# Work moved between engines and phases around the layer boundaries: last weight split, first layer-1 transposes and clears, final store

A Trainium2 kernel in raw Bass, reviewed for correctness before it was run.

## The reference

~~~python
import numpy as np
import jax
import jax.numpy as jnp
def _softmax(x, axis=-1):
    return jax.nn.softmax(x, axis=axis)
def _gelu(x):
    return jax.nn.gelu(x, approximate=True)
def _silu(x):
    return jax.nn.silu(x)
def _sigmoid(x):
    return jax.nn.sigmoid(x)
def _layernorm(x, axis=-1, eps=1e-05):
    m = jnp.mean(x, axis=axis, keepdims=True)
    v = jnp.var(x, axis=axis, keepdims=True)
    return (x - m) / jnp.sqrt(v + eps)
def _scatter_add(tgt, idx, src, axis=0):
    return tgt.at[idx].add(src)
def _segment_sum(src, seg, n):
    return jax.ops.segment_sum(src, seg, n)
kernel_name = 'mk_gnn_preln_d2_gnn_r64_b1fb55'
def setup_inputs(seed: int=0):
    np.random.seed(seed)
    _w = jnp.asarray
    def _rec_inputs():
        import jax
        import jax.numpy as jnp
        _gk = jax.random.key(seed)
        x = -0.0002117 + 1 * jax.random.normal(jax.random.fold_in(_gk, 1), (10000, 512), jnp.float32)
        src = jax.random.randint(jax.random.fold_in(_gk, 2), (2500,), 0, 10000, jnp.int32)
        dst = jax.random.randint(jax.random.fold_in(_gk, 3), (2500,), 0, 10000, jnp.int32)
        _o = jnp.argsort(dst, stable=True)
        src = src[_o]
        dst = dst[_o]
        edge_type_3 = jax.random.randint(jax.random.fold_in(_gk, 12), (2500,), 0, 3, jnp.int32)
        return (x, src, dst, edge_type_3)
    x, src, dst, edge_type_3 = _rec_inputs()
    def _L0_gnn_setup():
        import jax, jax.numpy as jnp
        import numpy as np
        N_NODES = 50000
        N_EDGES = 156000
        D_IN = 512
        D_OUT = 512
        NUM_RELATIONS = 3
        EPS = 0.0
        key = jax.random.key(seed)
        ks = jax.random.split(key, 10)
        s = 1.0 / np.sqrt(D_IN)
        so = 1.0 / np.sqrt(D_OUT)
        return {'x': jax.random.normal(ks[0], (N_NODES, D_IN), dtype=jnp.float32), 'edge_index': jax.random.randint(ks[1], (2, N_EDGES), 0, N_NODES, dtype=jnp.int64), 'edge_type': jax.random.randint(ks[2], (N_EDGES,), 0, NUM_RELATIONS, dtype=jnp.int64), 'W_self': jax.random.uniform(ks[3], (D_IN, D_OUT), jnp.float32, -s, s), 'b_self': jax.random.uniform(ks[4], (D_OUT,), jnp.float32, -s, s), 'W1': jax.random.uniform(ks[5], (NUM_RELATIONS, D_IN, D_OUT), jnp.float32, -s, s), 'b1': jax.random.uniform(ks[6], (NUM_RELATIONS, D_OUT), jnp.float32, -s, s), 'W2': jax.random.uniform(ks[7], (NUM_RELATIONS, D_OUT, D_OUT), jnp.float32, -so, so), 'b2': jax.random.uniform(ks[8], (NUM_RELATIONS, D_OUT), jnp.float32, -so, so)}
    _L0_gnn_all = _L0_gnn_setup()
    _L0_gnn_in = {k: v for k, v in _L0_gnn_all.items() if k in ('W_self', 'b_self', 'W1', 'b1', 'W2', 'b2')}
    del _L0_gnn_all
    def _L1_gnn_setup():
        import jax, jax.numpy as jnp
        import numpy as np
        N_NODES = 100000
        N_EDGES = 12500
        DIM = 512
        key = jax.random.key(seed)
        k1, k2, k3, k4 = jax.random.split(key, 4)
        scale = 1.0 / np.sqrt(DIM)
        embedding = jax.random.normal(k1, (N_NODES, DIM), dtype=jnp.float32)
        edge_index = jax.random.randint(k2, (2, N_EDGES), 0, N_NODES, dtype=jnp.int64)
        W_gcn = jax.random.normal(k3, (DIM, DIM), dtype=jnp.float32) * scale
        b_gcn = jnp.zeros((DIM,), dtype=jnp.float32)
        W_dense = jax.random.normal(k4, (DIM, DIM), dtype=jnp.float32) * scale
        b_dense = jnp.zeros((DIM,), dtype=jnp.float32)
        return {'embedding': embedding, 'edge_index': edge_index, 'W_gcn': W_gcn, 'b_gcn': b_gcn, 'W_dense': W_dense, 'b_dense': b_dense}
    _L1_gnn_all = _L1_gnn_setup()
    _L1_gnn_in = {k: v for k, v in _L1_gnn_all.items() if k in ('W_gcn', 'b_gcn', 'W_dense', 'b_dense')}
    del _L1_gnn_all
    return {'x': x, 'src': src, 'dst': dst, 'edge_type_3': edge_type_3, 'L0_gnn_W_self': _L0_gnn_in['W_self'], 'L0_gnn_b_self': _L0_gnn_in['b_self'], 'L0_gnn_W1': _L0_gnn_in['W1'], 'L0_gnn_b1': _L0_gnn_in['b1'], 'L0_gnn_W2': _L0_gnn_in['W2'], 'L0_gnn_b2': _L0_gnn_in['b2'], 'L1_gnn_W_gcn': _L1_gnn_in['W_gcn'], 'L1_gnn_b_gcn': _L1_gnn_in['b_gcn'], 'L1_gnn_W_dense': _L1_gnn_in['W_dense'], 'L1_gnn_b_dense': _L1_gnn_in['b_dense']}
def reference(x, src, dst, edge_type_3, L0_gnn_W_self, L0_gnn_b_self, L0_gnn_W1, L0_gnn_b1, L0_gnn_W2, L0_gnn_b2, L1_gnn_W_gcn, L1_gnn_b_gcn, L1_gnn_W_dense, L1_gnn_b_dense):
    import jax
    import jax.numpy as jnp
    def _L0_gnn_ref(x, edge_index, edge_type, W_self, b_self, W1, b1, W2, b2):
        import jax, jax.numpy as jnp
        import numpy as np
        N_NODES = 50000
        N_EDGES = 156000
        D_IN = 512
        D_OUT = 512
        NUM_RELATIONS = 3
        EPS = 0.0
        n_nodes = x.shape[0]
        src, dst = (edge_index[0], edge_index[1])
        x_src = x[src]
        out = x @ W_self + b_self
        for r in range(NUM_RELATIONS):
            mask = (edge_type == r).astype(x.dtype)[:, None]
            agg = jax.ops.segment_sum(x_src * mask, dst, num_segments=n_nodes)
            h = (1.0 + EPS) * x + agg
            h = jnp.maximum(h @ W1[r] + b1[r], 0.0) @ W2[r] + b2[r]
            out = out + h
        return out
    def _L1_gnn_ref(embedding, edge_index, W_gcn, b_gcn, W_dense, b_dense):
        import jax, jax.numpy as jnp
        import numpy as np
        N_NODES = 100000
        N_EDGES = 12500
        DIM = 512
        N = embedding.shape[0]
        loop = jnp.arange(N, dtype=edge_index.dtype)
        src = jnp.concatenate([edge_index[0], loop])
        dst = jnp.concatenate([edge_index[1], loop])
        deg = jax.ops.segment_sum(jnp.ones_like(dst, dtype=embedding.dtype), dst, num_segments=N)
        dinv = jnp.where(deg > 0, jax.lax.rsqrt(deg), 0.0)
        norm = dinv[src] * dinv[dst]
        h = embedding @ W_gcn
        msg = h[src] * norm[:, None]
        agg = jax.ops.segment_sum(msg, dst, num_segments=N) + b_gcn
        return agg @ W_dense + b_dense
    edge_index = jnp.stack([src, dst])
    h = jnp.maximum(_layernorm(x, axis=-1), 0.0)
    x = x + _L0_gnn_ref(h, edge_index, edge_type_3, L0_gnn_W_self, L0_gnn_b_self, L0_gnn_W1, L0_gnn_b1, L0_gnn_W2, L0_gnn_b2)
    h = jnp.maximum(_layernorm(x, axis=-1), 0.0)
    x = x + _L1_gnn_ref(h, edge_index, L1_gnn_W_gcn, L1_gnn_b_gcn, L1_gnn_W_dense, L1_gnn_b_dense)
    return x
_drawn_inputs = setup_inputs
def setup_inputs(seed=0):
    import zlib
    import numpy as np
    out = dict(_drawn_inputs(seed))
    spreads = {'L1_gnn_b_gcn': (0.0, 0.1), 'L1_gnn_b_dense': (0.0, 0.1)}
    factors = {'L0_gnn_b1': 3.463}
    for name, (base, spread) in spreads.items():
        noise = np.random.default_rng([zlib.crc32(name.encode()), seed]).standard_normal(out[name].shape)
        drawn = base * np.exp(spread * noise) if base else spread * noise
        out[name] = jnp.asarray(drawn.astype(out[name].dtype))
    for name, factor in factors.items():
        out[name] = (out[name] * factor).astype(out[name].dtype)
    return out
~~~

## The kernel before

This version passed the check below.

Parts that the change does not touch are left out, as marked.

~~~python
from contextlib import ExitStack
import concourse.bass as bass
from concourse import mybir
def build_program(nc, x, src, dst, edge_type, w_self, b_self, w1, b1, w2, b2, w_gcn, b_gcn, w_dense, b_dense, out):
    F32, F32R, BF16, I32 = mybir.dt.float32, mybir.dt.float32r, mybir.dt.bfloat16, mybir.dt.int32
    ALU, ACT, AX = mybir.AluOpType, mybir.ActivationFunctionType, mybir.AxisListType
    N, D = x.shape
    E = src.shape[0]
    R = w1.shape[0]
    P, J = 125, 4
    BN = P * J
    NB = N // BN
    KC = D // 128
    W = NB * R
    EJ = E // P
    SLOTS = 64
    MAXR = -(-E // SLOTS)
    XW = D + 4
    DINV, SCALE, SHIFT = D, D + 1, D + 2
    EPS = 1e-5
    ROUND = 12582912.0
    ABSENT = 20000.0
    STEPS = R * KC
    assert NB * BN == N and KC * 128 == D and EJ * P == E
    PARTS = ((0, 112), (112, P))
    x_blocks = x.rearrange("(b p j) d -> b p j d", p=P, j=J)
    out_blocks = out.rearrange("(b p j) d -> b p j d", p=P, j=J)
    mid = nc.dram_tensor("mid", [N, XW], F32, kind="Internal").ap()
    mid_blocks = mid.rearrange("(b p j) d -> b p j d", p=P, j=J)
    fused_dram = nc.dram_tensor("fused_w", [128, KC * D], F32, kind="Internal").ap()
    bias2_dram = nc.dram_tensor("bias2", [128, D], F32, kind="Internal").ap()
    slots_dram = nc.dram_tensor("slots", [MAXR, 128, 2, W], I32, kind="Internal").ap()
# ... lines 33 to 39 left out
    with ExitStack() as ctx:
        def sb(name, shape, dt=F32, into=ctx):
            return into.enter_context(nc.sbuf_tensor(name, shape, dt))
        def sem(name):
            return ctx.enter_context(nc.semaphore(name))
# ... lines 45 to 63 left out
        class Rows:
            LINKS = 6
# ... lines 66 to 122 left out
        class Nodes:
            LINKS = 7
# ... lines 125 to 170 left out
        class Rounds:
# ... lines 172 to 209 left out
            def on_scalar(self, act, rounds, w, banks, hi):
                def body(n, k):
                    self.rows.on_scalar(act, n)
                    for c in range(KC):
                        act.wait_ge(self.added, KC * n + c + 1)
                        act.activation(hi[:, c, :], banks[c % len(banks)][:, 0:BN], ACT.Copy).then_inc(self.high, 1)
                self.each(act, rounds, w, body)
            def on_tensor(self, pe, rounds, w, banks):
                def body(n, k):
                    pe.wait_ge(self.rows.ready, n + 1)
                    for c in range(KC):
                        if c >= len(banks):
                            pe.wait_ge(self.done, KC * n + c + 1 - len(banks) + 1)
                        pe.matmul(banks[c % len(banks)][:, 0:BN], self.rows.xr[:, c * 128:(c + 1) * 128],
                                  self.rows.select[:, :], start=True, stop=True).then_inc(self.summed, 1)
# ... lines 225 to 230 left out
        with prep:
# ... lines 232 to 256 left out
            with psum:
                def pb(name, shape):
                    return psum.enter_context(nc.psum_tensor(name, shape, F32))
# ... lines 260 to 267 left out
                ON_POOL = range(0, 5)
# ... lines 269 to 281 left out
                bias_up, bias2_up, bias2_copied = sem("bias_up"), sem("bias2_up"), sem("bias2_copied")
                def low_part(engine, i):
                    _, whole, hi, lo = weights[i]
                    engine.wait_ge(w_high, i + 1)
                    engine.tensor_tensor(lo, whole, hi.bitcast(F32), ALU.subtract)
                with nc.Block() as block:
                    @block.sync
                    def _(sp):
                        for i, a in enumerate((dst, edge_type, src)):
                            sp.dma_start(ints[:, i, :], a.rearrange("(p i) -> p i", p=P)).then_inc(edges_in, 16)
                        sp.dma_start(gcn[:, :, :], w_gcn.rearrange("(k p) n -> p k n", p=128)).then_inc(gcn_in, 16)
                        sp.dma_start(dense[:, :, :], w_dense.rearrange("(k p) n -> p k n", p=128))\
                            .then_inc(dense_in, 16)
                        for p0, p1 in PARTS:
                            sp.dma_start(h[p0:p1, :, :], x_blocks[0, p0:p1, :, :]).then_inc(x_in, 16)
                        for i, (w, whole, _, _) in enumerate(weights):
                            sp.dma_start(whole, w.rearrange("(k p) n -> p k n", p=128)).then_inc(w_in[i], 16)
                        sp.wait_ge(fused_copied, KC)
                        sp.dma_start(fused_dram, gcn[:, :, :].rearrange("p k n -> p (k n)")).then_inc(fused_out, 16)
                        sp.wait_ge(bias2_copied, 1)
                        sp.dma_start(bias2_dram, bias2[:, :]).then_inc(fused_out, 16)
                        sp.wait_ge(fused_out, 32)
                    @block.gpsimd
                    def _(pool):
# ... lines 306 to 333 left out
                    def _(act):
                        act.dma_start(b1_rows[:, :], b1.rearrange("r (m p) -> (r m) p", p=128)).then_inc(bias_in, 16)
                        act.dma_start(bg_rows[:, :], b_gcn.rearrange("(m p) -> m p", p=128)).then_inc(bias_in, 16)
                        act.dma_start(bias_rows[0:1, :], b_self[None, :]).then_inc(bias_in, 16)
                        act.dma_start(bias_rows[1:R + 1, :], b2).then_inc(bias_in, 16)
                        act.dma_start(dense_row[:, :], b_dense[None, :]).then_inc(bias_in, 16)
                        def high(i):
                            _, whole, hi, _ = weights[i]
                            act.wait_ge(w_in[i], 16)
                            act.activation(hi, whole, ACT.Copy).then_inc(w_high, 1)
                        def fused(m):
                            act.wait_ge(fused_up, m + 1)
                            act.activation(gcn[:, m, :], p_fuse[m % 2][:, :], ACT.Copy).then_inc(fused_copied, 1)
                        for k in range(KC):
                            act.wait_ge(gt_up, k + 1)
                            act.activation(gcn_t[:, k, :], p_fuse[k % 2][:, :], ACT.Copy).then_inc(gt_copied, 1)
                        fused(0)
                        high(0)
# ... lines 352 to 365 left out
                    def _(dve):
# ... lines 367 to 427 left out
                                inner = Chain(dve, slots_out, 4 * k).link
                                table(k, inner)
                                inner(dve.tensor_scalar(rank[:, :], rank[:, :], float(SLOTS), None, ALU.add))
                                choose()
                                dve.wait_ge(tables_free, k + 1)
                        one_hot(hot_p, iota_p, P, prt)
                        one_hot(hot_q, iota_q, NB * J, qidx).then_inc(hots_ready, 1)
                        dve.wait_ge(x_in, 32)
                        nodes.on_vector(dve, 0, h)
                        table(rounds, Chain(dve, slots_out, 4 * rounds).link)
                        dve.wait_ge(deg_up, 1)
                        dve.tensor_scalar(deg[:, :], p_deg[0:P, 0:NB * J], 1.0, None, ALU.add).then_inc(deg_ready, 1)
                        dve.wait_ge(cols_up, 1)
                        dve.tensor_copy(b1_col[:, :], p_cols[:, 0:STEPS])
                        dve.tensor_copy(bg_col[:, :], p_cols[:, 16:16 + KC]).then_inc(cols_copied, 1)
                        dve.wait_ge(bias_up, 1)
                        dve.tensor_copy(bias[:, :], p_count[:, :])
                        low_part(dve, 5)
                        dve.wait_ge(root_ready, 1)
                        link(dve.reciprocal(dinv[:, :], root[:, :]))
                        link(dve.tensor_tensor(y2[:, :], dinv[:, :], dinv[:, :], ALU.mult))
                        link(dve.tensor_tensor(y2[:, :], y2[:, :], deg[:, :], ALU.mult))
                        link(dve.tensor_scalar(y2[:, :], y2[:, :], -0.5, 1.5, ALU.mult, ALU.add))
                        link(dve.tensor_tensor(dinv[:, :], dinv[:, :], y2[:, :], ALU.mult))
                        low_part(dve, 6)
                        dve.wait_ge(bias2_up, 1)
                        dve.tensor_copy(bias2[:, :], p_fuse[2][:, :]).then_inc(bias2_copied, 1)
                    @block.tensor
                    def _(pe):
                        def fuse(m):
                            pe.wait_ge(gt_copied, KC)
                            if m >= 2:
                                pe.wait_ge(fused_copied, m - 1)
                            for k in range(KC):
                                mm = pe.matmul(p_fuse[m % 2][:, :], gcn_t[:, k, m * 128:(m + 1) * 128], dense[:, k, :],
                                               start=(k == 0), stop=(k == KC - 1))
                            mm.then_inc(fused_up, 1)
                        pe.wait_ge(consts, 1)
                        pe.wait_ge(gcn_in, 16)
                        for k in range(KC):
                            if k >= 2:
                                pe.wait_ge(gt_copied, k - 1)
                            for m in range(KC):
                                mm = pe.transpose(p_fuse[k % 2][:, m * 128:(m + 1) * 128],
                                                  gcn[:, m, k * 128:(k + 1) * 128], ident[:, :])
                            mm.then_inc(gt_up, 1)
# ... lines 474 to 479 left out
                        for m in range(KC - 1):
                            fuse(m)
                        pe.wait_ge(bias_in, 16 * 5)
                        pe.transpose(p_cols[:, 0:STEPS], b1_rows[:, :], ident[0:STEPS, 0:STEPS])
                        pe.transpose(p_cols[:, 16:16 + KC], bg_rows[:, :], ident[0:KC, 0:KC]).then_inc(cols_up, 1)
# ... lines 485 to 505 left out
                        pe.matmul(p_fuse[2][:, :], ones[0:1, :], dense_row[:, :], start=False, stop=True)\
                            .then_inc(bias2_up, 1)
        with layer0:
            res = sb("res0", [P, J, XW], F32, layer0)
# ... lines 510 to 518 left out
            out_bank = [layer0.enter_context(nc.psum_tensor(f"out_bank{j}", [128, 512], F32)) for j in range(J)]
            hid_bank = [layer0.enter_context(nc.psum_tensor(f"hid_bank{i}", [128, 512], F32)) for i in range(2)]
            sum_bank = [layer0.enter_context(nc.psum_tensor(f"sum_bank{i}", [128, 512], F32)) for i in range(2)]
# ... lines 522 to 531 left out
            with nc.Block() as block:
                @block.sync
                def _(sp):
                    def load(to, b, signal):
                        for p0, p1 in PARTS:
                            sp.dma_start(to[p0:p1, :, 0:D], x_blocks[b, p0:p1, :, :]).then_inc(signal, 16)
                    def store(b):
                        sp.wait_ge(outs.norm_ready, b + 1)
                        for p0, p1 in PARTS:
                            sp.dma_start(mid_blocks[b, p0:p1, :, :], res[p0:p1, :, :]).then_inc(stored, 16)
                        sp.wait_ge(stored, 32 * (b + 1))
                    sp.wait_ge(cleared, 1)
                    load(res, 0, res_in)
                    with sp.Fori(0, NB - 1) as b:
                        sp.wait_ge(t_done, 2 * (b + 1))
                        load(h, b + 1, x_in)
                        store(b)
                        load(res, b + 1, res_in)
                    sp.wait_ge(t_done, 2 * NB)
                    sp.dma_start(h_wide[:, :, :].rearrange("p k n -> p (k n)"), fused_dram).then_inc(fused_in, 16)
                    store(NB - 1)
                @block.gpsimd
                def _(pool):
                    rounds = load_rounds(pool)
                    last_row = pool.to_reg(N - 1)
                    pool.memset(rows.x[:, :], 0.0).then_inc(indexed, 1)
                    pool.memset(res[:, :, D:XW], 0.0).then_inc(cleared, 1)
                    def gather(w):
                        pool.wait_ge(rows.ready, w + 1)
                        pool.wait_ge(more.done, KC * (rounds * w) + 1)
                        pool.wait_ge(indexed, w + 1)
                        pool.sem_inc(gathers, 1)
# ... lines 564 to 569 left out
                    def residual(b):
                        pool.wait_ge(res_in, 32 * (b + 1))
                        pool.tensor_tensor(res[:, :, 0:D], res[:, :, 0:D],
                                           bias[0:P, :].unsqueeze(1).to_broadcast([P, J, D]), ALU.add)
                        pool.tensor_copy(res[:, :, DINV], dinv[:, bass.ds(J * b, J)]).then_inc(biased, 1)
                    gather(0)
                    gather(1)
# ... lines 577 to 584 left out
                def _(act):
                    rounds = load_rounds(act)
                    def transposed(b, half, free):
                        for c in (2 * half, 2 * half + 1):
                            act.wait_ge(t_done, 2 * b + half + 1)
                            act.wait_ge(agg_added, KC * R * b)
                            act.activation(ht[:, c, :], sum_bank[c % 2][:, 0:BN], ACT.Copy).then_inc(t_copied, 1)
                        if free:
                            act.wait_ge(*free)
                        for c in (2 * half, 2 * half + 1):
                            act.wait_ge(t_copied, KC * b + 2 * half + 2)
                            act.activation(g_hi[1][:, c, :], ht[:, c, :], ACT.Copy).then_inc(self_high, 1)
                    def summed(w, r, half, free):
                        if free:
                            act.wait_ge(*free)
                        for c in (2 * half, 2 * half + 1):
                            act.wait_ge(agg_added, KC * w + c + 1)
                            act.activation(g_hi[r][:, c, :], sum_bank[c % 2][:, 0:BN], ACT.Copy).then_inc(g_high, 1)
                    def hidden(b, s):
                        n = STEPS * b + s
# ... lines 605 to 665 left out
                def _(dve):
# ... lines 667 to 675 left out
                    def summed(w, r, half):
                        for c in (2 * half, 2 * half + 1):
                            bank = sum_bank[c % 2][:, 0:BN]
                            dve.wait_ge(agg_done, 2 * w + half + 1)
                            dve.tensor_tensor(bank, bank, ht[:, c, :], ALU.add).then_inc(agg_added, 1)
                        for c in (2 * half, 2 * half + 1):
                            dve.wait_ge(g_high, KC * w + c + 1)
# ... lines 683 to 689 left out
                    def evacuate(b):
                        dve.wait_ge(biased, b + 1)
                        for j in range(J):
                            dve.wait_ge(c_done, J * (STEPS * b + STEPS + 1) + j + 1)
                            dve.tensor_tensor(res[:, j, 0:D], res[:, j, 0:D], out_bank[j][0:P, :], ALU.add)\
                                .then_inc(evacuated, 1)
                    def stats(w):
                        dve.wait_ge(agg_done, 2 * w)
                        rows.stats_on_vector(dve, w, slot_col[:, bass.ds(w, 1)])
                    def body(b, more_blocks):
# ... lines 700 to 702 left out
                        summed(R * b + 1, 1, 1)
                        more.on_vector(dve, rounds, R * b + 1, sum_bank, g_hi[1], g_lo[1])
                        stats(R * b + 2)
                        hidden(b, 3)
# ... lines 707 to 710 left out
                        summed(R * b + 2, 2, 1)
                        more.on_vector(dve, rounds, R * b + 2, sum_bank, g_hi[2], g_lo[2])
                        hidden(b, 6)
                        if more_blocks:
# ... lines 715 to 728 left out
                        hidden(b, 10)
                        if more_blocks:
                            summed(R * (b + 1), 0, 0)
                        hidden(b, 11)
                        if more_blocks:
                            summed(R * (b + 1), 0, 1)
                            more.on_vector(dve, rounds, R * (b + 1), sum_bank, g_hi[0], g_lo[0])
                        evacuate(b)
                        dve.wait_ge(evacuated, J * (b + 1) + J)
                        outs.on_vector(dve, b, res)
                        if more_blocks:
                            hidden(b + 1, 0)
                            stats(R * (b + 1) + 1)
                            rows.split_on_vector(dve, R * (b + 1) + 1)
                    for ready in (rows.ready, more.done):
                        dve.sem_inc(ready, 1)
                    dve.sem_inc(evacuated, J)
                    dve.sem_inc(hid_ready, 2)
                    transposed(0, 0)
                    transposed(0, 1)
                    stats(0)
                    rows.split_on_vector(dve, 0)
                    summed(0, 0, 0)
                    summed(0, 0, 1)
                    more.on_vector(dve, rounds, 0, sum_bank, g_hi[0], g_lo[0])
                    hidden(0, 0)
                    stats(1)
                    rows.split_on_vector(dve, 1)
                    with dve.Fori(0, NB - 1) as b:
                        body(b, True)
                    body(NB - 1, False)
                @block.tensor
                def _(pe):
                    rounds = load_rounds(pe)
                    def transpose(b, half):
                        pe.wait_ge(nodes.ready, J * (b + 1))
                        if half:
                            pe.wait_ge(t_copied, KC * b + 2)
                        else:
                            pe.wait_ge(g_ready, KC * R * b)
                        for c in (2 * half, 2 * half + 1):
                            for j in range(J):
                                mm = pe.transpose(sum_bank[c % 2][:, j * P:(j + 1) * P],
                                                  h[:, j, c * 128:(c + 1) * 128], ident[0:P, 0:P])
                        mm.then_inc(t_done, 1)
                    def aggregate(w, half, banks_free):
                        pe.wait_ge(rows.ready, w + 2)
                        pe.wait_ge(*banks_free)
                        for c in (2 * half, 2 * half + 1):
                            mm = pe.matmul(sum_bank[c % 2][:, 0:BN], rows.xr[:, c * 128:(c + 1) * 128],
                                           rows.select[:, :], start=True, stop=True)
                        mm.then_inc(agg_done, 1)
# ... lines 781 to 792 left out
                    def own(b, nodes_of=range(J)):
                        pe.wait_ge(self_ready, KC * (b + 1))
                        for j in nodes_of:
                            pe.wait_ge(evacuated, J * b + j + 1)
                            for k in range(KC):
                                mm = split_product(pe, out_bank[j][0:P, :],
# ... lines 799 to 813 left out
                    def body(b, more_blocks):
# ... lines 815 to 842 left out
                        if more_blocks:
                            aggregate(w + 3, 0, (t_copied, KC * (b + 2)))
                        first(b, 11)
                        second(b, 10)
                        if more_blocks:
                            aggregate(w + 3, 1, (g_ready, KC * (w + 3) + 2))
                            more.on_tensor(pe, rounds, w + 3, sum_bank)
                        second(b, 11)
                        if more_blocks:
# ... lines 852 to 856 left out
                    own(0, (0, 1))
                    aggregate(0, 0, (t_copied, KC))
                    own(0, (2,))
                    aggregate(0, 1, (g_ready, 2))
                    own(0, (3,))
                    more.on_tensor(pe, rounds, 0, sum_bank)
                    first(0, 0)
                    with pe.Fori(0, NB - 1) as b:
                        body(b, True)
                    body(NB - 1, False)
        layer1 = ExitStack()
        with layer1:
            RES, TURN, TILES = 4, 4, 2 * R
            h = sb("h1", [P, J, D], F32, layer1)
            res = [sb(f"res1_{i}", [P, J, XW], F32, layer1) for i in range(RES)]
            ht = sb("ht1", [128, KC, BN], F32, layer1)
            g_hi = [sb(f"u_hi{i}", [128, KC, BN], F32R, layer1) for i in range(2)]
            g_lo = [sb(f"u_lo{i}", [128, KC, BN], F32R, layer1) for i in range(2)]
            index = [sb(f"index1_{i}", [128, 1], I32, layer1) for i in range(TILES)]
            rows = [Rows(f"rows1_{i}", layer1, False) for i in range(TILES)]
            more = Rounds("more1", layer1, mid, Rows("more_rows1", layer1, False))
            out_bank = [layer1.enter_context(nc.psum_tensor(f"y_bank{j}", [128, 512], F32)) for j in range(J)]
            sum_bank = [layer1.enter_context(nc.psum_tensor(f"u_bank{c}", [128, 512], F32)) for c in range(KC)]
            bias_in, cleared = sem("bias_in1"), sem("cleared1")
            res_in = [sem(f"mid_in{i}") for i in range(RES)]
            stored = [sem(f"out_stored{i}") for i in range(RES)]
            indexed, gathers = sem("indexed1"), sem("gathers1")
            rows_used = sem("rows_used1")
            h_ready, t_done, t_copied = sem("h_ready1"), sem("t_done1"), sem("t_copied1")
            agg_added, g_high, g_ready = sem("agg_added1"), sem("g_high1"), sem("g_ready1")
            out_done, evacuated, biased = sem("out_done1"), sem("evacuated1"), sem("biased1")
            def tile_of(r, turn, place):
                return rows[R * (place % 2) + r], TURN // 2 * turn + place // 2
            def turns(engine, body):
                with engine.Fori(0, NB // TURN - 1) as t:
                    for i in range(TURN):
                        body(TURN * t + i, t, i, NB)
                for i in range(TURN):
                    body(NB - TURN + i, NB // TURN - 1, i, TURN - i)
            with nc.Block() as block:
                @block.sync
                def _(sp):
                    def load(b, slot):
                        for p0, p1 in PARTS:
                            sp.dma_start(res[slot][p0:p1, :, :], mid_blocks[b, p0:p1, :, :]).then_inc(res_in[slot], 16)
                    def body(b, turn, i, left):
                        sp.wait_ge(evacuated, J * (b + 1) + J)
                        for p0, p1 in PARTS:
                            sp.dma_start(out_blocks[b, p0:p1, :, :], res[i][p0:p1, :, 0:D]).then_inc(stored[i], 16)
                        sp.wait_ge(stored[i], 32 * (turn + 1))
                        if left > RES:
                            load(b + RES, i)
                    load(0, 0)
                    sp.dma_start(bias[:, :], bias2_dram).then_inc(bias_in, 16)
                    sp.wait_ge(rows[R - 1].gathered, 16)
                    for i in range(1, RES):
                        load(i, i)
                    turns(sp, body)
                @block.gpsimd
                def _(pool):
                    rounds = load_rounds(pool)
                    last_row = pool.to_reg(N - 1)
                    def gather(b, place):
                        for r in range(R):
                            w, tile = R * b + r, R * (place % 2) + r
                            pool.wait_ge(rows_used, w + 1)
                            pool.tensor_copy(index[tile][:, :], slot_src[:, bass.ds(w, 1)]).then_inc(indexed, 1)
                            pool.wait_ge(indexed, w + 1)
                            pool.sem_inc(gathers, 1)
                            pool.indirect_dma_start(rows[tile].x[:, :], None, mid,
                                                    bass.IndirectOffsetOnAxis(index[tile][:, :], 0),
                                                    bounds_check=last_row, oob_is_err=False)\
                                .then_inc(rows[tile].gathered, 16)
                    def add_bias(b, place):
                        pool.wait_ge(h_ready, J * (b + 1))
                        to = res[place % RES]
                        pool.tensor_tensor(to[:, :, 0:D], to[:, :, 0:D],
                                           bias[0:P, :].unsqueeze(1).to_broadcast([P, J, D]), ALU.add)\
                            .then_inc(biased, 1)
                    def body(b, turn, i, left):
                        if left > 2:
                            gather(b + 2, i + 2)
                        if left > 1:
                            add_bias(b + 1, i + 1)
                            for r in range(R):
                                more.on_gpsimd(pool, rounds, R * (b + 1) + r, (g_ready, KC * (b + 2)), last_row)
                    pool.wait_ge(cleared, R)
                    gather(0, 0)
                    pool.wait_ge(cleared, TILES + 1)
                    gather(1, 1)
                    pool.wait_ge(bias_in, 16)
                    add_bias(0, 0)
                    for r in range(R):
                        more.on_gpsimd(pool, rounds, r, (g_ready, KC), last_row)
                    turns(pool, body)
                @block.scalar
                def _(act):
                    rounds = load_rounds(act)
                    def own(b, turn, place):
                        slot = place % RES
                        act.wait_ge(res_in[slot], 32 * (turn + place // RES + 1))
                        for j in range(J):
                            act.activation(h[:, j, :], res[slot][:, j, 0:D], ACT.Relu,
                                           bias=res[slot][:, j, SHIFT:SHIFT + 1],
                                           scale=res[slot][:, j, SCALE:SCALE + 1]).then_inc(h_ready, 1)
                    def split(turn, place):
                        for r in range(R):
                            tile, n = tile_of(r, turn, place)
                            tile.on_scalar(act, n)
                    def transposed(b):
                        for c in range(KC):
                            act.wait_ge(t_done, KC * b + c + 1)
                            act.activation(ht[:, c, :], sum_bank[c][:, 0:BN], ACT.Copy).then_inc(t_copied, 1)
                    def summed(b, place):
                        for c in range(KC):
                            act.wait_ge(agg_added, KC * b + c + 1)
                            act.activation(g_hi[place % 2][:, c, :], sum_bank[c][:, 0:BN], ACT.Copy).then_inc(g_high, 1)
                        for r in range(R):
                            more.on_scalar(act, rounds, R * b + r, sum_bank, g_hi[place % 2])
                    def body(b, turn, i, left):
                        if left > 1:
                            act.wait_ge(out_done, J * b + 1)
                            summed(b + 1, i + 1)
                        if left > 2:
                            split(turn, i + 2)
                            transposed(b + 2)
                        if left > 3:
                            own(b + 3, turn, i + 3)
                    own(0, 0, 0)
                    transposed(0)
                    split(0, 0)
                    own(1, 0, 1)
                    split(0, 1)
                    summed(0, 0)
                    transposed(1)
                    own(2, 0, 2)
                    turns(act, body)
                @block.vector
                def _(dve):
                    rounds = load_rounds(dve)
                    def split(b, turn, place):
                        for r in range(R):
                            tile, n = tile_of(r, turn, place)
                            dve.wait_ge(rows_used, R * b + r + 1)
                            tile.on_vector(dve, n, slot_col[:, bass.ds(R * b + r, 1)])
                    def summed(b, place):
                        hi, lo = g_hi[place % 2], g_lo[place % 2]
                        dve.wait_ge(rows_used, R * (b + 1) + TILES)
                        for c in range(KC):
                            bank = sum_bank[c][:, 0:BN]
                            dve.tensor_tensor(bank, bank, ht[:, c, :], ALU.add).then_inc(agg_added, 1)
                        for c in range(KC):
                            dve.wait_ge(g_high, KC * b + c + 1)
                            dve.tensor_tensor(lo[:, c, :], sum_bank[c][:, 0:BN], hi[:, c, :].bitcast(F32),
                                              ALU.subtract).then_inc(g_ready, 1)
                        for r in range(R):
                            more.on_vector(dve, rounds, R * b + r, sum_bank, hi, lo)
                    def evacuate(b, i):
                        dve.wait_ge(biased, b + 1)
                        for j in range(J):
                            dve.wait_ge(out_done, J * b + j + 2)
                            dve.scalar_tensor_tensor(res[i][:, j, 0:D], out_bank[j][0:P, :], res[i][:, j, DINV:DINV + 1],
                                                     res[i][:, j, 0:D], ALU.mult, ALU.add).then_inc(evacuated, 1)
                    def body(b, turn, i, left):
                        if left > 1:
                            summed(b + 1, i + 1)
                        if left > 2:
                            split(b + 2, turn, i + 2)
                        evacuate(b, i)
                    for tile in (*rows, more.rows):
                        dve.memset(tile.x[:, :], 0.0).then_inc(cleared, 1)
                    dve.sem_inc(evacuated, J)
                    dve.sem_inc(more.done, 1)
                    split(0, 0, 0)
                    summed(0, 0)
                    split(1, 0, 1)
                    turns(dve, body)
                @block.tensor
                def _(pe):
                    rounds = load_rounds(pe)
                    def transpose(b, first=False):
                        pe.wait_ge(h_ready, J * (b + 1))
                        for c in range(KC):
                            if not first:
                                pe.wait_ge(g_ready, KC * (b - 1) + c + 1)
                            for j in range(J):
                                mm = pe.transpose(sum_bank[c][:, j * P:(j + 1) * P],
                                                  h[:, j, c * 128:(c + 1) * 128], ident[0:P, 0:P])
                            mm.then_inc(t_done, 1)
                    def aggregate(b, turn, place):
                        for r in range(R):
                            tile, n = tile_of(r, turn, place)
                            pe.wait_ge(tile.ready, n + 1)
                            for c in range(KC):
                                if r == 0:
                                    pe.wait_ge(t_copied, KC * b + c + 1)
                                mm = pe.matmul(sum_bank[c][:, 0:BN], tile.xr[:, c * 128:(c + 1) * 128],
                                               tile.select[:, :], start=(r == 0), stop=(r == R - 1))
                            mm.then_inc(rows_used, 1)
                        for r in range(R):
                            more.on_tensor(pe, rounds, R * b + r, sum_bank)
                    def multiply(b, i, j):
                        pe.wait_ge(evacuated, J * b + j + 1)
                        for k in range(KC):
                            mm = split_product(pe, out_bank[j][0:P, :],
# ... lines 1062 to 1064 left out
                        mm.then_inc(out_done, 1)
                    def body(b, turn, i, left):
                        if left > 1:
                            aggregate(b + 1, turn, i + 1)
                        pe.wait_ge(g_ready, KC * (b + 1))
                        for j in range(J - 1):
                            multiply(b, i, j)
                        if left > 2:
                            transpose(b + 2)
                        multiply(b, i, J - 1)
                    pe.sem_inc(rows_used, TILES)
                    pe.sem_inc(out_done, 1)
                    transpose(0, True)
# ... lines 1078 to 1080 left out
_INS = ['x', 'src', 'dst', 'edge_type_3', 'L0_gnn_W_self', 'L0_gnn_b_self', 'L0_gnn_W1', 'L0_gnn_b1',
        'L0_gnn_W2', 'L0_gnn_b2', 'L1_gnn_W_gcn', 'L1_gnn_b_gcn', 'L1_gnn_W_dense', 'L1_gnn_b_dense']
def kernel(**inputs):
# ... lines 1084 to 1088 left out
    args = [nc.dram_tensor(name, a.shape, mybir.dt.from_np(a.dtype), kind="ExternalInput").ap()
            for name, a in arrays.items()]
    out = nc.dram_tensor("out", arrays["in_x"].shape, mybir.dt.float32, kind="ExternalOutput").ap()
# ... lines 1092 to 1094 left out
~~~

## The change

The change shortens the serial stretches at the start of each layer and at the end of the kernel. The last weight's low part moves out of the preparation block into the opening of layer 0's vector stream, and the fused bias is copied out sooner. In layer 1 the Pool engine clears the first gather tile so that gathering can begin early. The Vector engine evacuates block 0's transposes, which lets the Scalar engine go straight to the gathered rows and the next block. The last output block is stored one `j` slice at a time as each is evacuated.

~~~diff
--- before.py
+++ after.py
@@ -442,17 +442,16 @@
                         dve.tensor_copy(bg_col[:, :], p_cols[:, 16:16 + KC]).then_inc(cols_copied, 1)
                         dve.wait_ge(bias_up, 1)
                         dve.tensor_copy(bias[:, :], p_count[:, :])
                         low_part(dve, 5)
+                        dve.wait_ge(bias2_up, 1)
+                        dve.tensor_copy(bias2[:, :], p_fuse[2][:, :]).then_inc(bias2_copied, 1)
                         dve.wait_ge(root_ready, 1)
                         link(dve.reciprocal(dinv[:, :], root[:, :]))
                         link(dve.tensor_tensor(y2[:, :], dinv[:, :], dinv[:, :], ALU.mult))
                         link(dve.tensor_tensor(y2[:, :], y2[:, :], deg[:, :], ALU.mult))
                         link(dve.tensor_scalar(y2[:, :], y2[:, :], -0.5, 1.5, ALU.mult, ALU.add))
                         link(dve.tensor_tensor(dinv[:, :], dinv[:, :], y2[:, :], ALU.mult))
-                        low_part(dve, 6)
-                        dve.wait_ge(bias2_up, 1)
-                        dve.tensor_copy(bias2[:, :], p_fuse[2][:, :]).then_inc(bias2_copied, 1)
                     @block.tensor
                     def _(pe):
                         def fuse(m):
                             pe.wait_ge(gt_copied, KC)
@@ -743,8 +742,9 @@
                     for ready in (rows.ready, more.done):
                         dve.sem_inc(ready, 1)
                     dve.sem_inc(evacuated, J)
                     dve.sem_inc(hid_ready, 2)
+                    low_part(dve, len(weights) - 1)
                     transposed(0, 0)
                     transposed(0, 1)
                     stats(0)
                     rows.split_on_vector(dve, 0)
@@ -876,9 +876,9 @@
             rows = [Rows(f"rows1_{i}", layer1, False) for i in range(TILES)]
             more = Rounds("more1", layer1, mid, Rows("more_rows1", layer1, False))
             out_bank = [layer1.enter_context(nc.psum_tensor(f"y_bank{j}", [128, 512], F32)) for j in range(J)]
             sum_bank = [layer1.enter_context(nc.psum_tensor(f"u_bank{c}", [128, 512], F32)) for c in range(KC)]
-            bias_in, cleared = sem("bias_in1"), sem("cleared1")
+            bias_in, cleared, cleared_first = sem("bias_in1"), sem("cleared1"), sem("cleared_first")
             res_in = [sem(f"mid_in{i}") for i in range(RES)]
             stored = [sem(f"out_stored{i}") for i in range(RES)]
             indexed, gathers = sem("indexed1"), sem("gathers1")
             rows_used = sem("rows_used1")
@@ -899,8 +899,16 @@
                     def load(b, slot):
                         for p0, p1 in PARTS:
                             sp.dma_start(res[slot][p0:p1, :, :], mid_blocks[b, p0:p1, :, :]).then_inc(res_in[slot], 16)
                     def body(b, turn, i, left):
+                        if left == 1:
+                            for j in range(J):
+                                sp.wait_ge(evacuated, J * b + J + j + 1)
+                                for p0, p1 in PARTS:
+                                    sp.dma_start(out_blocks[b, p0:p1, j, :], res[i][p0:p1, j, 0:D])\
+                                        .then_inc(stored[i], 16)
+                            sp.wait_ge(stored[i], 32 * (turn + J))
+                            return
                         sp.wait_ge(evacuated, J * (b + 1) + J)
                         for p0, p1 in PARTS:
                             sp.dma_start(out_blocks[b, p0:p1, :, :], res[i][p0:p1, :, 0:D]).then_inc(stored[i], 16)
                         sp.wait_ge(stored[i], 32 * (turn + 1))
@@ -939,11 +947,13 @@
                         if left > 1:
                             add_bias(b + 1, i + 1)
                             for r in range(R):
                                 more.on_gpsimd(pool, rounds, R * (b + 1) + r, (g_ready, KC * (b + 2)), last_row)
-                    pool.wait_ge(cleared, R)
+                    pool.memset(rows[0].x[:, :], 0.0).then_inc(cleared_first, 1)
+                    pool.wait_ge(cleared_first, 1)
+                    pool.wait_ge(cleared, R - 1)
                     gather(0, 0)
-                    pool.wait_ge(cleared, TILES + 1)
+                    pool.wait_ge(cleared, TILES)
                     gather(1, 1)
                     pool.wait_ge(bias_in, 16)
                     add_bias(0, 0)
                     for r in range(R):
@@ -982,14 +992,13 @@
                             transposed(b + 2)
                         if left > 3:
                             own(b + 3, turn, i + 3)
                     own(0, 0, 0)
-                    transposed(0)
                     split(0, 0)
                     own(1, 0, 1)
-                    split(0, 1)
                     summed(0, 0)
                     transposed(1)
+                    split(0, 1)
                     own(2, 0, 2)
                     turns(act, body)
                 @block.vector
                 def _(dve):
@@ -1022,12 +1031,15 @@
                             summed(b + 1, i + 1)
                         if left > 2:
                             split(b + 2, turn, i + 2)
                         evacuate(b, i)
-                    for tile in (*rows, more.rows):
+                    for tile in (*rows[1:], more.rows):
                         dve.memset(tile.x[:, :], 0.0).then_inc(cleared, 1)
                     dve.sem_inc(evacuated, J)
                     dve.sem_inc(more.done, 1)
+                    for c in range(KC):
+                        dve.wait_ge(t_done, c + 1)
+                        dve.tensor_copy(ht[:, c, :], sum_bank[c][:, 0:BN]).then_inc(t_copied, 1)
                     split(0, 0, 0)
                     summed(0, 0)
                     split(1, 0, 1)
                     turns(dve, body)
~~~

## The check

The check is the build for the chip, then a run in the instruction-level simulator with its race detector on. The run must end, and the outputs must be finite and agree with the reference within bounds. The ways it can end:

A. it passes
B. a data race: two accesses to the same memory (SBUF, PSUM or DRAM) that nothing orders, a PSUM bank conflict among them
C. a semaphore race: a wait that different increments can meet, or an increment or clear that is not ordered with a wait and can change what the wait sees
D. deadlock or hang: instructions wait on each other for ever, whether the build finds the cycle, the simulator stops, or the run times out
E. NaN or inf turns up in an output or on the way
F. wrong values: finite, but they differ from the reference by more than the check allows
G. a read of memory that was never written or still holds another tile's data, or an access out of bounds
H. the build refuses the kernel: no space, an operand or instruction that the hardware rules do not allow, or a check of the builder such as low-precision accumulation
I. the chip stops the program with an error

## The review, before the run

**Layer-1 `h`, the riskiest place.** `h = sb("h1", [P, J, D], F32, layer1)` is a single buffer. ACT writes it in `own(b)`, and PE reads it in `transpose(b)` after `pe.wait_ge(h_ready, J * (b + 1))`. That wait orders write before read. The reverse order, read of block b before write of block b+1, has no wait in `own`, which waits only on `res_in[slot]`.

Before the change the reverse order came from ACT's program order. The sequence was `own(0)`, `transposed(0)`, `split(0, 0)`, `own(1)`, and `transposed(0)` waited for `t_done` up to 4. Now `transposed(0)` is gone from ACT, and DVE waits for `t_done` instead. ACT runs `own(0)`, `split(0, 0)`, `own(1)`.

Other paths from PE's `transpose(0, True)` to ACT's `own(1)`:
- `res_in[1]`: SP issues that load after `rows[R - 1].gathered`. Pool's gather waits for `cleared_first`, `cleared >= 2`, `indexed` and `rows_used`. The first `rows_used` values come from `pe.sem_inc(rows_used, TILES)`, which precedes the transpose. The DVE memsets precede its `t_done` waits.
- `split(0, 0)`: the body of `Rows.on_scalar` is not shown, but the old order limits it. ACT ran `split(0, 1)` before `summed(0, 0)`. DVE ran `split(1, 0, 1)` after its own `summed(0, 0)`, which needs `g_high` from ACT's `summed(0, 0)`. Had a tile's first `on_scalar` waited for that tile's `on_vector`, the passing version would have deadlocked. So `split(0, 0)` does not carry DVE's progress past its copies.

ACT's next wait that implies the transposes are done is `agg_added` in `summed(0, 0)`, after `own(1)` has already overwritten `h[:, j, :]`. Nothing orders the two. The gather latency probably lets PE finish first, so values may come out right, but an ordering-based detector should report it. Later blocks are safe: `own(2)` follows `transposed(1)`, and `own(b + 3)` follows `transposed(b + 2)`.

**`ht`, `sum_bank`, `t_copied`.** DVE copies bank c after `t_done >= c + 1`, and PE's `aggregate` overwrites it after `t_copied >= c + 1`. DVE later reads `ht` after `rows_used >= 9`, which PE reaches only past `t_copied >= 4`. That gives the same-engine semaphore ordering the Trainium skill's VectorE page asks for. ACT's first `t_copied` increment needs `t_done >= 5`, hence `g_ready`, hence all four DVE increments. The two producers are ordered. Safe.

**Clears.** DVE clears five row tiles and `more.rows`, six increments. Pool waits for 2, then for `TILES` = 6. `rows[0]` has its own semaphore and wait. Safe.

**Final store.** `left == 1` occurs only at b = 19, turn = 4, i = 3. The waits are 76 + 4 + j + 1, matching the four initial plus per-slice increments. `stored[3]` stands at 128 after four turns. Eight DMAs add 128, and the wait is 32 * (4 + 4) = 256. Each slice is disjoint from the ones DVE is still writing. Safe.

**ACT reorder and deadlock.** `transposed(1)` needs `h_ready >= 8` from `own(1)` and `g_ready` from DVE's first `summed`. Both precede any need for `split(0, 1)`. DVE's `t_done` waits need only `own(0)` and PE. No cycle.

**Preparation.** `bias2_up` comes from PE's last matmul, and nothing shown makes it depend on `dinv`. SP waits for `bias2_copied` before the store. Safe.

**Last `low_part`.** `w_high >= 7` is met in the preparation block. PE's first weight use waits for `self_ready`, produced later in DVE order. `hot_p` under `hots_ready` appears to rely on the same in-order completion. The allocation of `whole` is hidden. Seven separate 8 KiB stages beside 112 KiB of split weights would crowd SBUF, so a view of `lo` is likely. A small doubt remains.

**Numerics.** An fp32 `tensor_copy` from PSUM replaces an fp32 ACT Copy. No concern.

Least trust: ACT's `own(1, 0, 1)` against PE's `transpose(0, True)` on `h`.

A 9%, B 83%, C 2%, D 1%, E 0.5%, F 1.5%, G 2%, H 1%, I 0%.
Forecast: B.

## The result

The version failed with a data race.

~~~text
RaceCondition: Single-core race (core 0)
WRITE(h1) without proper synchronization with prior op READ(h1) which is PE instruction #7363, but this WRITE is only synchronized with PE instructions through #7362.
Prior Instruction I-8373 :  PE Matmult wait:S[h_ready1]>=4 out=[dt.float32@u_bank0_set:[[512, 128], [1, 125]]] in=[dt.float32@ident_set:[[128, 125], [1, 125]], dt.float32@h1_set:[[2048, 125], [1, 128]]] start_tensor_calc=True stop_tensor_calc=True is_transpose=True tile_size=(128, 128) tile_position=(0, 0) 
Current Instruction I-5142 : ACT Activation wait:S[mid_in1]>=32 out=[dt.float32@h1_set:[[2048, 125], [1, 512]]] in=[dt.float32@res1_1_set:[[2064, 125], [1, 512]], dt.float32@res1_1_set+514:[[2064, 125], [1, 1]], dt.float32@res1_1_set+513:[[2064, 125], [1, 1]], 0] func=ActivationFunctionType.Relu  update:S[h_ready1]++1
~~~

## The repair

A later version passed the same check. Against the failing version:

~~~diff
--- before.py
+++ after.py
@@ -988,18 +988,19 @@
                             act.wait_ge(out_done, J * b + 1)
                             summed(b + 1, i + 1)
                         if left > 2:
                             split(turn, i + 2)
                             transposed(b + 2)
                         if left > 3:
                             own(b + 3, turn, i + 3)
                     own(0, 0, 0)
                     split(0, 0)
+                    act.wait_ge(t_done, KC)
                     own(1, 0, 1)
                     summed(0, 0)
                     transposed(1)
                     split(0, 1)
                     own(2, 0, 2)
                     turns(act, body)
                 @block.vector
                 def _(dve):
                     rounds = load_rounds(dve)
~~~

## Why

**The fault.** Layer 1 has one node buffer, `h = sb("h1", [P, J, D], F32, layer1)`. ACT's `own(b)` writes it, and PE's `transpose(b)` reads it. Write before read is ordered by `pe.wait_ge(h_ready, J * (b + 1))`. Read of block b before the write of block b + 1 has no wait inside `own`, which waits only on `res_in[slot]`.

In the version that passed, that reverse order came from ACT's program order. ACT ran `own(0, 0, 0)`, `transposed(0)`, `split(0, 0)`, `own(1, 0, 1)`. Inside `transposed(0)`, the line `act.wait_ge(t_done, KC * b + c + 1)` climbs to `t_done >= 4`. PE raises `t_done` once per chunk, after that chunk's four transposes, so 4 means all 16 reads of block 0 are done.

The change moved block 0's evacuation to DVE and deleted `transposed(0)` from ACT. The `t_done` wait moved to DVE with the copy, as `dve.wait_ge(t_done, c + 1)`. ACT now reaches `own(1, 0, 1)` with nothing that reports PE's progress through `transpose(0, True)`. Its next wait that implies it, `agg_added` in `summed(0, 0)`, comes after the overwrite.

**The message.** Three details identify the writer. It waits on `S[mid_in1]>=32`, which is `res_in[1]` at 32 * (0 + 0 + 1). It reads `res1_1` at offsets 514 and 513, which are `SHIFT` and `SCALE`. It writes 512 columns from the start of `h1`. That is `own(1, 0, 1)` at j = 0.

The reader carries `S[h_ready1]>=4` and goes from the first 128 columns of `h1` to the start of `u_bank0`. That is `transpose(0, True)` at c = 0, j = 0, the first read of `h1` by PE. It is PE #7363, and the write is ordered only through #7362. Whatever orders `own(1, 0, 1)` against PE therefore stops one instruction short of the first transpose.

One path that ends before the transpose can be read in the code. `res_in[1]` depends on SP's wait for `rows[R - 1].gathered`. That depends on Pool's gather, which waits for `rows_used`, and `pe.sem_inc(rows_used, TILES)` stands before the transpose.

**The repair.** The one added line is `act.wait_ge(t_done, KC)`, placed before `own(1, 0, 1)`. With `KC` = 4 it demands every transpose of block 0. Block 1's transposes cannot supply the count, because they wait for `h_ready >= 8` and those increments come from `own(1)` itself. It cannot hang either: `transpose(0, True)` needs only `h_ready >= 4` from `own(0)`, which is earlier in ACT's order, and skips the `g_ready` wait.

This is a cure. It restores the missing dependency of the write on the reads. Later blocks needed nothing: `own(2, 0, 2)` still follows `transposed(1)`, and in the loop `own(b + 3, turn, i + 3)` follows `transposed(b + 2)`.

Every other part of the change is unaltered in the repaired version, which passed. The move of `low_part`, the earlier bias copy, Pool's clear of `rows[0]`, the sliced final store and DVE's copies into `ht` therefore needed no repair to pass this check.

**Not settled.** The run does not show whether any value came out wrong, since the checker reported missing order. Nor does it show which instruction #7362 is.

## On a chip

It could do harm: if ACT's write overtook the PE reads, block 1's rows would enter block 0's transposes and give wrong values with nothing to stop them. The Trainium skill's architecture overview says engines run in parallel and that unsynchronised access to the same memory is a real hazard. Whether ACT would ever win this race is not shown: no chip run is given, and `own(1, 0, 1)` also waits for a load that follows a gather.

## The review in hindsight

The review named the fault and the pair of accesses. The deciding step was to ask, for the single buffer `h`, what ordered read before the next write, and to see that it was "ACT's program order" through `transposed(0)`, now gone.

It then closed the indirect paths. It followed `res_in[1]` back through SP and Pool to `pe.sem_inc(rows_used, TILES)`, which precedes the transpose. The message agrees, with ordering that stops just before the first read.

For `split(0, 0)` it argued from the passing version. Had that wait depended on DVE's matching work, the old order of `split(0, 1)` before ACT's `summed(0, 0)` would have deadlocked. That inference holds.

Its verdict that later blocks are safe is borne out by the repair, which guards only `own(1, 0, 1)`. The doubt it left on `low_part` is answered by the repaired run, where that move is unchanged.

## What to carry to other kernels

When work moves from one engine to another, list every wait that moves with it, and ask what later instructions on the old engine relied on that wait. A wait inside a copy may also be the only thing that protects a different buffer, here the source of the transposes whose result was copied. For a single-buffered tile, find the wait that orders the last read before the next write separately from the one that orders write before read. Check the prologue on its own, since the steady loop may keep an order that the first trips have lost.
